# A change to a kernel

A Trainium2 kernel in raw Bass. Each change is traced through the code before it is run; then its result is given, and at the end why.

## The inputs

The reference program's inputs, by name, type and shape:

~~~text
x: float32 [3125, 256]
src: int32 [50000]
dst: int32 [50000]
edge_attr_2: float32 [50000, 2]
L0_gnn_W_forward: float32 [64, 256]
L0_gnn_W_reverse: float32 [64, 256]
L0_gnn_attn_forward: float32 [1, 4, 64]
L0_mix_Wq: float32 [4, 256, 256]
L0_mix_Wk: float32 [4, 256, 256]
L0_mix_Wv: float32 [4, 256, 256]
L0_mix_Wo: float32 [4, 256, 256]
L0_mix_bo: float32 [4, 256]
L0_mix_ln1_g: float32 [4, 256]
L0_mix_ln1_b: float32 [4, 256]
L0_mix_W1: float32 [4, 256, 1024]
L0_mix_b1: float32 [4, 1024]
L0_mix_W2: float32 [4, 1024, 256]
L0_mix_b2: float32 [4, 256]
L0_mix_ln2_g: float32 [4, 256]
L0_mix_ln2_b: float32 [4, 256]
L0_ffn_gate_w: float32 [256, 8]
L0_ffn_gate_b: float32 [8]
L0_ffn_W1: float32 [8, 256, 512]
L0_ffn_b1: float32 [8, 512]
L0_ffn_W2: float32 [8, 512, 256]
L0_ffn_b2: float32 [8, 256]
L1_gnn_weight: float32 [512, 256]
L1_gnn_bias: float32 [256]
L1_mix_w_qkv: float32 [256, 768]
L1_mix_b_qkv: float32 [768]
L1_mix_kln_g: float32 [32]
L1_mix_kln_b: float32 [32]
L1_mix_vln_g: float32 [32]
L1_mix_vln_b: float32 [32]
L1_mix_w1: float32 [256, 256]
L1_mix_b1: float32 [256]
L1_mix_w2: float32 [256, 256]
L1_mix_b2: float32 [256]
L1_ffn_Wr: float32 [256, 8]
L1_ffn_br: float32 [8]
L1_ffn_W1: float32 [8, 256, 256]
L1_ffn_b1: float32 [8, 256]
L1_ffn_g1: float32 [8, 256]
L1_ffn_be1: float32 [8, 256]
L1_ffn_m1: float32 [8, 256]
L1_ffn_v1: float32 [8, 256]
L1_ffn_W2: float32 [8, 256, 256]
L1_ffn_b2: float32 [8, 256]
L1_ffn_g2: float32 [8, 256]
L1_ffn_be2: float32 [8, 256]
L1_ffn_m2: float32 [8, 256]
L1_ffn_v2: float32 [8, 256]
L1_ffn_Wo: float32 [8, 256, 256]
L1_ffn_bo: float32 [8, 256]
~~~

## The kernel

This version passes the check below. Parts that the changes do not touch are left out, as marked.

~~~python
from contextlib import ExitStack, contextmanager
import concourse.bass as bass
from concourse import mybir
F32 = mybir.dt.float32
R32 = mybir.dt.float32r
I32 = mybir.dt.int32
ALU = mybir.AluOpType
ACT = mybir.ActivationFunctionType
AX = mybir.AxisListType
P = 128
D = 256
H = D // P
N = 3125
TP = 125
NT = N // TP
GT = 5
NG = NT // GT
TS = TP + 1
E = 50000
CH = 128
NCH = 400
RW = 100
RR = NCH // RW
CG = 10
NCG = NCH // CG
GC = CG // 2
PR = CG // 2
NPR = NCH // 2
W = 48
WS = 128
# ... lines 31 to 34 left out
TW = 2 * MF + 2 * MH
# ... lines 36 to 39 left out
    def __call__(self, instruction, by=1):
# ... lines 41 to 46 left out
    def link(self, engine, instruction):
        self(instruction)
        engine.wait_ge(self.sem, self.value)
    def join(self, engine):
        engine.wait_ge(self.sem, self.value)
# ... lines 52 to 67 left out
NE = 8
MT = 4
# ... lines 70 to 78 left out
UG = RR
UB = 2
# ... lines 81 to 87 left out
NUN = 32
# ... lines 89 to 92 left out
Y_EXP = Y_MOE + NT
# ... lines 94 to 98 left out
NGP = 60
NGA = NGR - NGP
W_KV = NGA - 2 * NG
NB_LOW = 2
LOW = NB_LOW * GT * TP
# ... lines 104 to 110 left out
Y_TAB = Y_EXP + 2 * NUN
# ... lines 112 to 118 left out
def build(nc, ctx, a, out):
    def sem(name):
        return ctx.enter_context(nc.semaphore(name))
    def sb(name, shape, dt=F32, scope=ctx):
        return scope.enter_context(nc.sbuf_tensor(name, shape, dt))
# ... lines 124 to 126 left out
    table1 = dram("table1", (N, 2 * D))
# ... lines 128 to 130 left out
    ident = sb("ident", [P, P])
    blocks = sb("blocks", [P, P])
    ones = sb("ones", [P, P])
    iota_i = sb("iota_i", [P, WS], I32)
    iota = sb("iota", [P, WS])
# ... lines 136 to 140 left out
    posT = sb("posT", [P, NCH])
    slot_i = sb("slot_i", [1, RW], I32)
    side = sb("side", [TP, 2, RW])
    rest_i = sb("rest_i", [1, 1], I32)
# ... lines 145 to 162 left out
    bnraw = sb("bnraw", [2 * 5 * NE, D], F32, s0a)
    bnp = sb("bnp", [P, 2, 5, NE * H], F32, s0a)
    bnh = sb("bnh", [P, 2, NE * H], F32, s0a)
# ... lines 166 to 186 left out
    pa = ctx.enter_context(nc.psum_tensor("pa", [P, 3, 512], F32))
    pb = ctx.enter_context(nc.psum_tensor("pb", [P, 2, 512], F32))
    pt = ctx.enter_context(nc.psum_tensor("pt", [P, 2, 512], F32))
    pg = ctx.enter_context(nc.psum_tensor("pg", [P, 1, 512], F32))
# ... lines 191 to 193 left out
    gat = sb("gat", [P, 2, GC, TW], F32, sg)
# ... lines 195 to 202 left out
    x0 = sb("x0", [TP, NT, D], F32, s1)
    src_r = sb("src_r", [RW, RR, CH], I32, s1)
    dst_r = sb("dst_r", [RW, RR, CH], I32, s1)
    attr_r = sb("attr_r", [RW, RR, CH, 2], F32, s1)
    srcf = sb("srcf", [RW, RR, CH], F32, s1)
    dstf = sb("dstf", [RW, RR, CH], F32, s1)
    relf = sb("relf", [RW, RR, CH], F32, s1)
    restf = sb("restf", [RW, RR, CH], F32, s1)
    tmpf = sb("tmpf", [RW, RR, CH], F32, s1)
    basef = sb("basef", [RW, RR // 2], F32, s1)
    rowmax = sb("rowmax", [RW, 1], F32, s1)
    restm = sb("restm", [1, 1], F32, s1)
# ... lines 215 to 228 left out
    posf = sb("posf", [RW, RR, CH], F32, s1)
    wrapf = sb("wrapf", [RW, RR, CH], F32, s1)
    row_i = sb("row_i", [P, 1], I32, s1)
    rowf = sb("rowf", [P, 1], F32, s1)
    g_base, g_slot, g_node, g_first, g_end = [sb(k, [RW, 1], F32, s1) for k in ("g_base", "g_slot", "g_node", "g_first", "g_end")]
    g_thr = sb("g_thr", [RW, NT - 1], F32, s1)
    g_cmp = sb("g_cmp", [RW, NT - 1], F32, s1)
    g_diag = sb("g_diag", [RW, RW], F32, s1)
# ... lines 237 to 364 left out
    rw = [sb(f"rw{k}", [P, H, D], R32, s7) for k in range(2)]
# ... lines 366 to 379 left out
    trow1 = sb("trow1", [TP, GT, 2, D], R32, s7k)
# ... lines 381 to 446 left out
    def edge_group(n):
        return NGP + n if n < NGA else n - NGA
# ... lines 449 to 457 stand in the diff
    C_BIAS = [C_SOFT[0] + 1 + 3 * len(HALVES[0])]
# ... lines 459 to 462 left out
    unit_banks = [[pa[:, i] for i in range(3)], [pt[:, i] for i in range(2)]]
    kv_banks = [pg[:, 0], pb[:, 1]]
    ret_banks = [pg[:, 0], pt[:, 0]]
# ... lines 466 to 469 left out
    for n in ("stage x_ld edge_ld w_ld const pool_w dve_w dve_go act_go pe_go "
              "mvr sdr hn_ready t_ps t_hi t_lo y_ps y_used row_st "
# ... lines 472 to 476 left out
              "n_st n_rs n_ap n_T n_hi n_lo h_st h_rs h_ap h_T h_hi h_lo q_sm q_T q_hi q_lo m_ps m_add "
              "kp_ps k_ev qp_ps q_ev kmax km_T km_red km_d km_go bc_ps k_sub k_corr k_exp q_sub q_exp "
              "t_acc cs_up tn_go tn_T ta_go cx_ps cx_go mo_ps mo_hi mo_lo d_ps d_add "
              "xin_ld p6_ld lg_go ex_go cw_go e_ready "
              "t1_st z_ready p7_ld kv_go sq_go kv_ready pe7 dve7 g7 "
              "ra_ld ra_used ra_oh ra_mm ra_w rb_ld rb_in rb_oh rb_mm rb_w rb_sum "
              "cwt cwg_in row_go rw0 rw1 rw2 rw3 rw4 o1_ready "
              "p9_ld f_ld0 f_ld1 f_split bn_go act9").split():
        s[n] = sem(n)
    past = {}
    for new, old, value in (("e_ld0", "wq_ld", 128), ("e_ld1", "bo_ld", 128), ("e_ld2", "wvo_ld", 128), ("e_ld3", "sm_ld", 320),
                            ("row2_st0", "row_st", 32 * NG + 16), ("row2_st1", "x_ld", 32), ("x_ld1", "p7_ld", 0), ("x_ld2", "p9_ld", 0),
                            ("x_ld3", "f_ld0", 0), ("x_ld4", "f_ld1", 0), ("be6_ld", "w_ld", 48),
                            ("tab_go", "tn_go", NL), ("acc1_0", "ta_go", NL), ("xg_ld0", "gat0", 16 * GC * NCG), ("xg_ld1", "gat1", 16 * GC * NCG),
# ... lines 491 to 496 left out
    xg = a["x"].rearrange("(g t p) d -> g p t d", g=NG, p=TP)
    og = out.rearrange("(g t p) d -> g p t d", g=NG, p=TP)
    def x_loaded(g):
        return s[f"x_ld{g}"] if g else s["x_ld"]
    def by_rows(dst, src_):
        for rows in (slice(0, 112), slice(112, TP)):
            yield dst[rows], src_[rows]
# ... lines 504 to 558 left out
    def _(sp):
# ... lines 560 to 564 left out
        part = E - full * row
        wide_ = full // 16 * 16
        srcs = src_r[:, :, :].rearrange("p r e -> p (r e)")
        dsts = dst_r[:, :, :].rearrange("p r e -> p (r e)")
        attrs = attr_r[:, :, :, :].rearrange("p r e c -> p (r e c)")
        def edge_rows(to, flat, first, n, at=0, size=row, k=1):
            sp.dma_start(to[first:first + n, at * k:(at + size) * k],
                         flat[(first * row + at) * k:((first + n - 1) * row + at + size) * k].rearrange("(p e) -> p e", p=n)
                         ).then_inc(s["edge_ld"], 16)
        def pad_rows(to, flat, k=1):
# ... lines 575 to 595 stand in the diff
            sp.dma_start(bor[:, l % 2, :], a["L0_mix_bo"][l:l + 1]).then_inc(s["bo_ld"], 16)
            sp.dma_start(b2r[:, l % 2, :], a["L0_mix_b2"][l:l + 1].to_broadcast([2, D])).then_inc(s["bo_ld"], 16)
# ... lines 598 to 612 left out
        for g in range(NG):
            sp.wait_ge(s["y_used"], g * GT + GT + 3)
            for to, of in by_rows(t0[g], trow[:, g * GT:(g + 1) * GT, :]):
                sp.dma_start(to, of).then_inc(s["row_st"], 16)
        sp.wait_ge(s["row_st"], 32 * NG + 16)
# ... lines 618 to 651 left out
        for to, of in by_rows(xin[:, :, :], a["x"].rearrange("(t p) d -> p t d", p=TP)):
# ... lines 653 to 668 left out
        for e in range(NE):
# ... lines 670 to 676 left out
            if e < NG:
                sp.wait_ge(s["hn_ready"], T_MOE + (e + 1) * GT + 1)
                for to, of in by_rows(table2.rearrange("(g t p) c -> g p t c", g=NG, p=TP)[e], gate_rows(e)[:, :, :]):
                    sp.dma_start(to, of).then_inc(s[f"row2_st{e % 2}"], 16)
        def p9(out_, in_):
            sp.dma_start(out_, in_).then_inc(s["p9_ld"], 16)
# ... lines 683 to 685 left out
        def p7(out_, in_, slow=False):
            sp.dma_start(out_, in_, allow_slow_non_contiguous=slow).then_inc(s["p7_ld"], 16)
        sp.wait_ge(s["tab_go"], past["tab_go"] + 1)
        experts = unit_experts(mybir.EngineType.SP)
        def up_weights(u):
            if u >= 3:
                sp.wait_ge(s["up_ps"], F_MOE + (u - 2) * MT)
# ... lines 693 to 696 left out
        for u in range(NUN):
# ... lines 698 to 702 left out
            if u == 0:
# ... lines 704 to 708 left out
                for n, part in enumerate("gb"):
                    of = a[f"L1_mix_kln_{part}"]
                    for b in range(P // AD):
                        p7(kcol[b * AD:(b + 1) * AD, n:n + 1], of.rearrange("(p o) -> p o", o=1), True)
# ... lines 713 to 715 left out
                p7(mraw[:, 0:H, :], a["L1_mix_w1"].rearrange("(h p) n -> p h n", p=P))
                p7(mraw[:, H:2 * H, :], a["L1_mix_w2"].rearrange("(h p) n -> p h n", p=P))
# ... lines 718 to 727 stand in the diff
        def expert_loads(w):
            if w:
                sp.wait_ge(s["f_split"], w)
# ... lines 731 to 733 left out
        def store_half(b):
            for g in HALVES[b]:
                sp.wait_ge(s["y_used"], 3 + y_unit(max(m for m in range(NM) if UNIT_LIST[m][1] == g)) + SUB[1][1])
                for to, of in by_rows(og[g], z[:, g * GT:(g + 1) * GT, :]):
                    sp.dma_start(to, of).then_inc(s["out_st"], 16)
        sp.wait_ge(s["dve7"], 3)
        expert_loads(0)
        sp.wait_ge(s["const"], 6)
# ... lines 742 to 752 left out
    def _(pool):
        me = Tally(s["pool_w"])
        nc.gpsimd.memset(dst_r[96:RW, :, :], -1).then_inc(s["const"], 1)
        pool.wait_ge(s["const"], 1)
# ... lines 757 to 763 left out
        me(nc.gpsimd.affine_select(out=ident[:, :], in_=ident[:, :], compare_op=ALU.not_equal, fill=1.0,
                                   base=0, pattern=[[-1, P]], channel_multiplier=1))
        bl = blocks[:, :].rearrange("p (b e) -> p b e", e=32)
        me(nc.gpsimd.affine_select(out=bl, in_=bl, compare_op=ALU.is_ge, fill=0.0,
                                   base=0, pattern=[[-32, 4], [0, 32]], channel_multiplier=1))
        me.join(pool)
        me(nc.gpsimd.affine_select(out=bl, in_=bl, compare_op=ALU.is_ge, fill=0.0,
                                   base=31, pattern=[[32, 4], [0, 32]], channel_multiplier=-1))
# ... lines 772 to 774 left out
        pool.nop().then_inc(s["const"], 1)
        for g in range(NG):
            tiles = slice(g * GT, (g + 1) * GT)
            pool.wait_ge(s["mvr"], g + 1)
            me.link(pool, nc.gpsimd.tensor_tensor(x_rs[:, tiles], x_ve[:, tiles], x_half[:, :], ALU.pow))
            nc.gpsimd.tensor_tensor(x_nr[:, tiles], x_nm[:, tiles], x_rs[:, tiles], ALU.mult).then_inc(s["sdr"], 1)
        stage_end(pool, 1)
# ... lines 782 to 787 stand in the diff
                                        ).then_inc(s[f"gat{i % 2}"], 16)
        def n_root(l, g, part):
# ... lines 790 to 792 left out
            me.link(pool, nc.gpsimd.tensor_tensor(n_rs[:, j], n_ve[:, j], mhalf[:, j], ALU.pow))
# ... lines 794 to 804 left out
        pool.nop().then_inc(s["const"], 1)
# ... lines 806 to 808 left out
        for part in range(2):
# ... lines 810 to 841 left out
        nc.gpsimd.memset(acc[:, 0:2, :], 0.0).then_inc(s["const"], 1)
        ones_column(0)
        ones_column(1)
        def weigh_hots(n):
# ... lines 846 to 848 left out
            for at in (slice(0, 4), slice(4, CG)):
                cols = slice(n * CG + at.start, n * CG + at.stop)
# ... lines 851 to 867 left out
        me(nc.gpsimd.affine_select(out=tri[:, :, :], in_=tri[:, :, :], compare_op=ALU.is_ge, fill=0.0,
                                   base=-1, pattern=[[1, NE], [-1, NE]], channel_multiplier=0))
        me(nc.gpsimd.affine_select(out=um[:, :], in_=um[:, :], compare_op=ALU.is_ge, fill=0.0,
                                   base=-1, pattern=[[1, TP]], channel_multiplier=-1))
        me.join(pool)
        pool.nop().then_inc(s["const"], 1)
# ... lines 874 to 878 left out
        for u in range(NUN):
            if u >= 2:
                pool.wait_ge(s["xg_T"], past["xg_T"] + u - 1)
            for i in range(2):
# ... lines 883 to 888 stand in the diff
            if t >= 4:
                pool.wait_ge(s["cg_used"], past["cg_used"] + t - 3)
            for k in range(2):
# ... lines 892 to 901 stand in the diff
                for c in range(UC):
                    pool.indirect_dma_start(out=x_rows[:, 0, c, :].bitcast(F32), out_offset=None, in_=table1,
# ... lines 904 to 906 left out
        def fetch_groups(groups):
# ... lines 908 to 914 stand in the diff
                                            ).then_inc(s[f"rw{n % UB}"], 16)
        def out_root(h):
            t = TILES[h]
            pool.wait_ge(s["sq_go"], 2 * NT + h + 1)
            nc.gpsimd.tensor_tensor(ssr[:, t:t + 1], ss[:, t:t + 1], w_half[:, :], ALU.pow).then_inc(s["row_go"], 1)
        def row_root(h):
            t = TILES[h]
            pool.wait_ge(s["mvr"], Q_FFN1 + h + 1)
            me.link(pool, nc.gpsimd.tensor_tensor(w_rs[:, t:t + 1], w_ve[:, t:t + 1], w_half[:, :], ALU.pow))
            nc.gpsimd.tensor_tensor(w_nr[:, t:t + 1], w_nm[:, t:t + 1], w_rs[:, t:t + 1], ALU.mult).then_inc(s["sdr"], 1)
        def head_roots(first, end):
            for n in range(first, end + 2):
                if n - 2 >= first:
# ... lines 928 to 934 stand in the diff
            me(nc.gpsimd.memset(b[:, :, :], 0.0))
        me(nc.gpsimd.memset(w_half[:, :], -0.5))
        me.join(pool)
        pool.nop().then_inc(s["const"], 1)
        head_roots(0, NTA)
        fetch_groups(range(NGA + UB, NGR))
# ... lines 941 to 943 left out
    def _(pe):
# ... lines 945 to 954 left out
        def y_product(y, k, j, rhs, cols=D, free=1):
            pe.wait_ge(s["y_used"], y + free)
# ... lines 957 to 961 left out
        pe.nop().then_inc(s["act_used"], 4)
        pe.nop().then_inc(s["t_ps"], GT)
        pe.wait_ge(s["const"], 2)
        pe.wait_ge(s["w_ld"], 48)
        for w in range(2):
            for h in range(H):
                nc.tensor.transpose(pb[:, 0, (w * H + h) * MF:(w * H + h + 1) * MF],
                                    wfr[:, w, h * P:(h + 1) * P], ident[0:MF, 0:MF])
        nc.tensor.transpose(pb[0:MF, 1, 0:MH], att[:, :], ident[0:MH, 0:MH]).then_inc(s["pe_go"], 1)
        pe.wait_ge(s["dve_go"], 1)
        for w in range(2):
            for h in range(H):
# ... lines 974 to 991 stand in the diff
                pe.wait_ge(s["t_hi"], t + 1)
                pe.wait_ge(s["t_lo"], t + 1)
            for h in range(H):
                last = nc.tensor.transpose(pt[:, t % 2, h * P:h * P + TP], z[:, t, h * P:(h + 1) * P], ident[0:TP, 0:TP])
            last.then_inc(s["t_ps"], 1)
        turn_rows(0)
        for t in range(NT):
# ... lines 999 to 1001 left out
            pe.wait_ge(s["y_used"], t + 1)
# ... lines 1003 to 1008 stand in the diff
            for k in range(parts):
                last = hi_lo_products(pb[:, f % 2, 0:n], lambda l: lhs(l, k), lambda r: rhs(r, k), k == 0, k == parts - 1)
            return last.then_inc(s["up_ps"], 1)
        def down(F, f, tiles, rhs, first, last, banks=unit_banks[0]):
# ... lines 1013 to 1265 left out
        nc.tensor.transpose(pb[0:MH, 0, 0:P], hmax[:, :], ident[:, :]).then_inc(s["pe_go"], 1)
        pe.wait_ge(s["dve_go"], 6 + RR)
        nc.tensor.matmul(pb[:, 1, 0:MH], ones[0:MH, :], hd4[:, :], start=True, stop=True).then_inc(s["pe_go"], 1)
# ... lines 1269 to 1305 left out
        pe.wait_ge(s["const"], 5)
# ... lines 1307 to 1313 left out
        def tile_logits(n):
            g, j = divmod(n, GT)
            pe.wait_ge(s["t_hi"], T_MOE + n + 3)
            if g >= 2 and j == 0:
                pe.wait_ge(s["y_used"], Y_MOE + (g - 1) * GT + 3)
# ... lines 1319 to 1326 left out
        pe.wait_ge(s["dve_go"], 8 + RR)
        nc.tensor.matmul(pa[0:TP, 0, 0:NT * NE], um[:, :], sel[:, :, :].rearrange("p t e -> p (t e)"), start=True, stop=True)
        nc.tensor.matmul(pa[:, 1, 0:NT * NE], ones[0:TP, :], sel[:, :, :].rearrange("p t e -> p (t e)"), start=True, stop=True).then_inc(s["pe_go"], 1)
        for g in range(NG):
            pe.wait_ge(s["dve_go"], 9 + RR + g)
# ... lines 1332 to 1335 left out
            last.then_inc(s["pe_go"], 1)
# ... lines 1337 to 1354 left out
        def expert_down(u, f):
            F = F_MOE + u * MT + f
# ... lines 1357 to 1359 left out
            for i in range(2):
                mm = nc.tensor.matmul(y_banks[u % 2][i][:, 0:D], hid[:, f, i * P:(i + 1) * P],
                                      e2[:, expert_of(experts, u), f, :].rearrange("p o d -> p (o d)"), start=f == 0, stop=f == MT - 1)
# ... lines 1363 to 1368 stand in the diff
        experts = unit_experts(mybir.EngineType.PE)
        for b in range(4):
# ... lines 1371 to 1375 left out
        for n in range(NUN * MT):
            u, f = divmod(n, MT)
            if n + 1 < NUN * MT:
# ... lines 1379 to 1389 stand in the diff
            pe.wait_ge(s["t_hi"], n + 1)
            pe.wait_ge(s["t_lo"], n + 1)
            for h in range(H):
                last = nc.tensor.transpose(pt[:, t % 2, h * P:h * P + TP], hn[:, t % GT, h * P:(h + 1) * P], ident[0:TP, 0:TP])
            last.then_inc(s["t_ps"], 1)
        def table_product(t):
            pe.wait_ge(s["t_lo"], T_L1 + t + 3)
            pe.wait_ge(s["y_used"], Y_TAB + t + 1)
# ... lines 1398 to 1415 left out
        def group_sums(n, to):
            pe.wait_ge(*rows_landed(n))
# ... lines 1418 to 1427 left out
        def kv_product(t, k):
            pe.wait_ge(s["y_used"], Y_L1 + 2 * t + k + 1)
# ... lines 1430 to 1433 left out
        def kv_sums(t):
            pe.wait_ge(s["kv_ready"], t + 1)
# ... lines 1436 to 1439 left out
            nc.tensor.matmul(v_bank[:, 0:D].rearrange("p (h c) -> p h c", h=H), ones[0:TP, :], kv[:, 4 * j + 2:4 * j + 4, 0:P], **at
                             ).then_inc(s["g7"], 1)
        for _ in range(6):
            nc.tensor.matmul(pb[:, 1, 0:P], ones[:, :], ones[:, :], start=True, stop=True)
        pe.wait_ge(s["dve7"], 1)
# ... lines 1445 to 1607 left out
    def _(act):
# ... lines 1609 to 1763 left out
        for part in range(2):
# ... lines 1765 to 1802 left out
        nc.scalar.activation(ex[:, 0, 0:1], ones[:, 0:1], ACT.Exp).then_inc(s["act_go"], 1)
# ... lines 1804 to 1806 left out
        act.wait_ge(s["dve_go"], 7 + RR)
# ... lines 1808 to 1834 left out
        nc.scalar.activation(hid[:, 0, 0:1], ones[:, 0:1], ACT.Gelu).then_inc(s["act_go"], 1)
# ... lines 1836 to 1843 left out
        act.nop().then_inc(s["f_hi"], NUN * MT)
# ... lines 1845 to 1853 left out
        def row_upper(t):
            act.wait_ge(s["t_ps"], GT + T_L1 + t + 1)
            nc.scalar.activation(xT[0][:, t // GT, :, t % GT * TS:t % GT * TS + TP],
# ... lines 1857 to 1864 stand in the diff
            t = g * GT
            act.wait_ge(s["row_go"], g + 1)
# ... lines 1867 to 1879 left out
            row_upper(t + 4)
            if g + 1 < NG:
# ... lines 1882 to 1888 stand in the diff
                act.wait_ge(s["y_used"], Y_L1 + 2 * n + 5)
                nc.scalar.activation(kvq[:, j, :, :].rearrange("p k (h c) -> p (k h) c", h=H), kv[:, 4 * j:4 * j + 4, 0:P], ACT.Square
                                     ).then_inc(s["sq_go"], 1)
                nc.scalar.activation(z[:, n, :], z[:, n, :], ACT.Identity, bias=r7[:, 1, n:n + 1], scale=r7[:, 2, n:n + 1]).then_inc(s["z_ready"], 1)
            if n:
                act.wait_ge(s["kv_go"], n)
                nc.scalar.activation(kvm[:, (n - 1) % GT, :], kvm[:, (n - 1) % GT, :], ACT.Sqrt).then_inc(s["sq_go"], 1)
        def unit_hidden(F, f, to, n, func, bias, scale=1.0, free=None):
# ... lines 1897 to 1924 left out
        for part in range(2):
# ... lines 1926 to 1970 left out
        act.wait_ge(s["bn_go"], 3)
# ... lines 1972 to 1987 left out
    def _(dve):
        me = Tally(s["dve_w"])
# ... lines 1990 to 2000 left out
        def norm_apply(q, t0, src):
            dve.wait_ge(s["sdr"], q + 1)
            me.link(dve, nc.vector.reciprocal(rstd[:, :], sd[:, :]))
            for j in range(GT):
                dve.wait_ge(s["t_ps"], t0 + j + 1)
                nc.vector.tensor_scalar(hn[:, j, :], src(j), mv[:, j, 0:1], rstd[:, j:j + 1],
                                        ALU.subtract, ALU.mult).then_inc(s["hn_ready"], 1)
# ... lines 2008 to 2010 left out
        def lower(t, j):
            dve.wait_ge(s["t_hi"], t + 3)
            nc.vector.tensor_tensor(hT[1][:, :, j, 0:TP],
                                    pt[:, j % 2, 0:H * P].rearrange("p (h c) -> p h c", h=H)[:, :, 0:TP],
                                    hT[0][:, :, j, 0:TP], ALU.subtract).then_inc(s["t_lo"], 1)
        dve.nop().then_inc(s["hn_ready"], 1)
        for n in ("row_st", "t1_st"):
            dve.nop().then_inc(s[n], 16)
        dve.nop().then_inc(s["g7"], 1)
        dve.nop().then_inc(s["t_lo"], 2)
        dve.nop().then_inc(s["f_lo"], 2)
        dve.nop().then_inc(s["y_used"], 3)
        dve.wait_ge(s["pe_go"], 1)
        nc.vector.tensor_copy(attT[:, :], pb[0:MF, 1, 0:MH]).then_inc(s["dve_go"], 1)
# ... lines 2025 to 2027 left out
        dve.wait_ge(s["pe_go"], 2)
# ... lines 2029 to 2034 left out
        nc.vector.tensor_tensor(wcat[1][:, :, :], wcf[:, :, :], wcat[0][:, :, :], ALU.subtract).then_inc(s["dve_go"], 1)
        def x_stats(g):
            tiles = range(g * GT, (g + 1) * GT)
            dve.wait_ge(x_loaded(g), 32)
            for t in tiles:
                me(nc.vector.bn_stats(x_bn[:, t, :], x0[:, t, :]))
            me.join(dve)
            for t in tiles:
                me(nc.vector.bn_aggr(x_mv[:, t, :], x_bn[:, t, :]))
            me.join(dve)
            of = slice(g * GT, (g + 1) * GT)
# ... lines 2046 to 2107 stand in the diff
            dve.wait_ge(s["t_hi"], t + 3)
# ... lines 2109 to 2114 stand in the diff
            return part.rearrange("p o d -> p (o d)") if n == 1 else part
# ... lines 2116 to 2118 left out
        def lower_f(F, f, n):
            dve.wait_ge(s["f_hi"], F + 3)
            nc.vector.tensor_tensor(act_[1][:, f % 4, 0:n], gf[:, f % 2, 0:n], act_[0][:, f % 4, 0:n],
                                    ALU.subtract).then_inc(s["f_lo"], 1)
        def add_y(y, k, out_ap, in_ap, F=None):
            if F is None:
                dve.wait_ge(s["y_ps"], y + 1)
            else:
                dve.wait_ge(s["act_used"], F + 5)
                dve.nop().then_inc(s["y_ps"], 1)
            nc.vector.tensor_tensor(out_ap, pa[0:TP, k, 0:D], in_ap, ALU.add).then_inc(s["y_used"], 1)
# ... lines 2130 to 2139 left out
        dve.wait_ge(s["const"], 3)
# ... lines 2141 to 2427 left out
        for part in range(2):
# ... lines 2429 to 2500 left out
        nc.vector.tensor_reduce(hmax[:, :], hpart[:, :, :].rearrange("p k h -> p h k"), AX.X, ALU.max).then_inc(s["dve_go"], 1)
        dve.wait_ge(s["pe_go"], 4 + RR)
        me.link(dve, nc.vector.tensor_reduce(hm4[:, :], pb[0:MH, 0, 0:P], AX.X, ALU.max))
        nc.vector.tensor_tensor(hd4[:, :], ident[0:MH, 0:MH], hm4[:, 0:1].to_broadcast([MH, MH]), ALU.mult).then_inc(s["dve_go"], 1)
        dve.wait_ge(s["pe_go"], 5 + RR)
        nc.vector.scalar_tensor_tensor(hmb[:, :], pb[:, 1, 0:MH], -1.0, ones[:, 0:MH], ALU.mult, ALU.mult).then_inc(s["dve_go"], 1)
# ... lines 2507 to 2668 left out
        nc.vector.tensor_tensor(sel[:, :, :], fs[0:TP, 0], fs[0:TP, 1], ALU.add).then_inc(s["dve_go"], 1)
# ... lines 2670 to 2706 left out
        for g in range(NG):
            if g == 2:
                experts_of_units()
            if g >= 2:
                dve.wait_ge(s["pe_go"], 5 + RR + g)
# ... lines 2712 to 2718 left out
            nc.vector.tensor_tensor(oha[:, g % 2], oha[:, g % 2],
                                    idf[:, tiles].unsqueeze(1).unsqueeze(3).to_broadcast(hot_a), ALU.mult).then_inc(s["dve_go"], 1)
# ... lines 2721 to 2726 left out
        dve.wait_ge(s["pe_go"], 11 + RR)
        dve.wait_ge(s["tab_go"], past["tab_go"] + 1)
        nc.vector.tensor_copy(tabi[:, :], pg[:, 0, 0:2 * NUN]).then_inc(s["tab_go"], 1)
        experts = unit_experts(mybir.EngineType.DVE)
        def x_keep(u):
            dve.wait_ge(s["xg_T"], past["xg_T"] + u + 1)
            if u >= 2:
                dve.wait_ge(s["up_ps"], F_MOE + (u - 1) * MT)
            nc.vector.tensor_copy(xtT[:, u % 2], pt[:, u % 2, :].rearrange("p (k n) -> p k n", k=H)).then_inc(s["xg_up"], 1)
        def keep_y(u):
            for i in range(2):
                if i == 0:
                    dve.wait_ge(s["y_ps"], Y_EXP + 2 * u + 1)
                else:
                    dve.wait_ge(s["act_used"], F_MOE + u * MT + MT + 4)
                    dve.nop().then_inc(s["y_ps"], 1)
# ... lines 2743 to 2752 left out
        def centre_weights(h):
# ... lines 2754 to 2756 left out
            me.link(dve, nc.vector.tensor_reduce(means, w4, AX.X, ALU.add))
# ... lines 2758 to 2760 left out
        def split_weights(h):
            w3 = qw[:, h, :].rearrange("p (a x) -> p a x", x=3 * AD)
            for k in range(2):
# ... lines 2764 to 2769 stand in the diff
            if u + 2 < NUN:
                x_keep(u + 2)
            if u == 8:
                dve.wait_ge(s["p7_ld"], 32 + 16 * 25)
# ... lines 2774 to 2776 left out
            if u in (11, 12):
                split_weights(u - 11)
# ... lines 2779 to 2788 stand in the diff
        for k in range(2):
            me(nc.vector.memset(xT[k][:, :, :, :].rearrange("p g h (t c) -> p (g h t) c", c=TS)[:, :, TP:TS].bitcast(F32), 0.0))
        def lower_rows(t):
            dve.wait_ge(s["t_hi"], T_L1 + t + 3)
            at = slice(t % GT * TS, t % GT * TS + TP)
            nc.vector.tensor_tensor(xT[1][:, t // GT, :, at], pt[:, t % 2, 0:H * P].rearrange("p (h c) -> p h c", h=H)[:, :, 0:TP],
                                    xT[0][:, t // GT, :, at], ALU.subtract).then_inc(s["t_lo"], 1)
        def table_lower(t):
            dve.wait_ge(s["tr_hi"], past["tr_hi"] + t + 1)
            nc.vector.tensor_tensor(trow1[:, t % GT, 1, :], pa[0:TP, t % 3, 0:D], trow1[:, t % GT, 0, :], ALU.subtract).then_inc(s["y_used"], 1)
# ... lines 2799 to 2832 left out
        def one_hots1(n):
            if n < NGR:
                at = edge_group(n) * UG
                nc.vector.tensor_tensor(oh1[:, n % UB], iota[:, 0:TP].unsqueeze(1).to_broadcast([P, UG, TP]),
                                        posT[:, at:at + UG].unsqueeze(2).to_broadcast([P, UG, TP]), ALU.is_equal).then_inc(s["o1_ready"], 1)
# ... lines 2838 to 2848 left out
        def add_group(n, sums, last=None):
# ... lines 2850 to 2909 left out
            nc.vector.tensor_scalar(kvm[:, j, :], kvm[:, j, :], 1.0 / AD, EPS, ALU.mult, ALU.add).then_inc(s["kv_go"], 1)
# ... lines 2911 to 2919 left out
        nc.vector.tensor_copy(qT[:, :, :], pt[:, :, 0:D]).then_inc(s["dve7"], 1)
# ... lines 2921 to 3017 left out
        for part in range(2):
# ... lines 3019 to 3116 left out
~~~

## The check

Each version is built for the chip and then run in the instruction-level simulator with its race detector on. The run must end, and the outputs must be finite and agree with the reference within bounds. A version can fail by a data race, a semaphore race, a deadlock, NaN or inf, wrong values, a read of memory that it has not written, or a refusal by the build. The simulator fills memory that was never written with NaN and refuses most reads of bytes that still belong to an earlier tile. The race detector takes semaphore waits and drains, with what follows from them, as order. Queue order serves between TensorE's matmuls and transposes, except in the row-tile case below; on another engine it does not order a compute instruction's write after an earlier compute instruction's read, whatever the distance. It also counts as data races, when nothing orders them, two engines on one PSUM bank and 32-partition quadrant, reads included; two matmuls from different row tiles of one tiling mode into one bank and quadrant; and two Pool instructions in which different Q7 cores both read or both write the same 16 partitions, the cores being counted from each operand's start partition. A wait on an engine's compute instruction covers its earlier compute instructions. Most reads of SBUF or PSUM bytes last written under another tensor's name are refused, padding included.

## Change 1, to the kernel above

~~~diff
--- before.py
+++ after.py
@@ -449,9 +449,9 @@
     def burst(m):
         k = NGA + m // 4 * 5 + m % 4
         return range(k, k + (2 if m % 4 == 3 else 1)) if m < NMA else range(0)
-    def rows_landed(n):
+    def rows_landed(n, blocks=UG):
         b = n % UB
-        return s[f"rw{b}"], 16 * UG * (n // UB + 1) + len(range(b, NT, 4)) * 32
+        return s[f"rw{b}"], 16 * UG * (n // UB) + 16 * blocks + len(range(b, NT, 4)) * 32
     def groups_added(n):
         return NPR + PR + 2 * n
     C_SOFT = [len(HALVES[0]) + 1]
@@ -575,21 +575,26 @@
             sp.dma_start(to[full:full + 1, part * k:row * k], flat[0:(row - part) * k].rearrange("(p e) -> p e", p=1)).then_inc(s["edge_ld"], 16)
             sp.dma_start(to[full + 1:RW, :], flat[0:(RW - full - 1) * row * k].rearrange("(p e) -> p e", e=row * k)).then_inc(s["edge_ld"], 16)
         flat_attr = a["edge_attr_2"].rearrange("e c -> (e c)")
+        def x_rows_load(g):
+            for to, of in by_rows(x0[:, g * GT:(g + 1) * GT, :], xg[g]):
+                sp.dma_start(to, of).then_inc(x_loaded(g), 16)
+        x_rows_load(0)
         edge_rows(dsts, a["dst"], 0, wide_)
         edge_rows(srcs, a["src"], 0, wide_)
-        edge_rows(attrs, flat_attr, 0, wide_, k=2)
+        x_rows_load(1)
         sp.wait_ge(s["const"], 1)
         edge_rows(dsts, a["dst"], wide_, full - wide_)
         edge_rows(dsts, a["dst"], full, 1, 0, part)
         edge_rows(srcs, a["src"], wide_, full - wide_)
         edge_rows(srcs, a["src"], full, 1, 0, part)
         pad_rows(srcs, a["src"])
+        x_rows_load(2)
+        edge_rows(attrs, flat_attr, 0, wide_, k=2)
         edge_rows(attrs, flat_attr, wide_, full - wide_, k=2)
         edge_rows(attrs, flat_attr, full, 1, 0, part, k=2)
         pad_rows(attrs, flat_attr, 2)
-        for g in range(NG):
-            for to, of in by_rows(x0[:, g * GT:(g + 1) * GT, :], xg[g]):
-                sp.dma_start(to, of).then_inc(x_loaded(g), 16)
+        for g in range(3, NG):
+            x_rows_load(g)
         def layer_loads(l):
             sp.dma_start(wqkr[:, :, 0:D], a["L0_mix_Wq"][l].rearrange("(h p) n -> p h n", p=P)).then_inc(s["wq_ld"], 16)
             sp.dma_start(wqkr[:, :, D:2 * D], a["L0_mix_Wk"][l].rearrange("(h p) n -> p h n", p=P)).then_inc(s["wq_ld"], 16)
@@ -718,10 +723,9 @@
                 p7(mb1[:, :], a["L1_mix_b1"].rearrange("(h p) -> p h", p=P), True)
         p7(bs2[:, 0, :], a["L1_mix_b2"].rearrange("(o n) -> o n", o=1).to_broadcast([TP, D]))
         p7(bs2[:, 1, :], a["L1_gnn_bias"].rearrange("(o n) -> o n", o=1).to_broadcast([TP, D]))
-        for g in range(NG):
-            sp.wait_ge(s["y_used"], 3 + Y_TAB + (g + 1) * GT)
-            for to, of in by_rows(table1.rearrange("(g t p) c -> g p t c", g=NG, p=TP)[g],
-                                  trow1[:, :, :, :].rearrange("p t k d -> p t (k d)").bitcast(F32)):
+        for t in range(NT):
+            sp.wait_ge(s["y_used"], 3 + Y_TAB + t + 1)
+            for to, of in by_rows(table1[t * TP:(t + 1) * TP], trow1[:, t % GT, :, :].rearrange("p k d -> p (k d)").bitcast(F32)):
                 sp.dma_start(to, of).then_inc(s["t1_st"], 16)
         p9(gwf[:, :, :], a["L1_ffn_Wr"].rearrange("(h p) e -> p h e", p=P))
         p9(lgb[:, :], a["L1_ffn_br"].rearrange("(o e) -> o e", o=1).to_broadcast([TP, NE]))
@@ -782,6 +786,8 @@
         def fetch(i):
             if i >= 2:
                 pool.wait_ge(s["msg_ready"], i - 1)
+            if i >= 1:
+                pool.wait_ge(s[f"gat{(i - 1) % 2}"], 16 * GC * ((i - 1) // 2 + 1))
             for c in range(GC):
                 pool.indirect_dma_start(out=gat[:, i % 2, c, :], out_offset=None, in_=table0,
                                         in_offset=bass.IndirectOffsetOnAxis(ap=srcT[:, i * GC + c:i * GC + c + 1], axis=0)
@@ -883,6 +889,9 @@
                 pool.indirect_dma_start(out=xtok[:, u % 2 * 2 + i, :], out_offset=None, in_=table2,
                                         in_offset=bass.IndirectOffsetOnAxis(ap=tabi[:, 2 * u + i:2 * u + i + 1], axis=0)
                                         ).then_inc(s[f"xg_ld{u % 2}"], 16)
+            if u == 4:
+                pool.wait_ge(s["bn_go"], 1)
+                nc.gpsimd.tensor_tensor(bnp[:, :, 3, :], bnp[:, :, 3, :], bnh[:, :, :], ALU.pow).then_inc(s["bn_go"], 1)
         for i in range(2):
             pool.wait_ge(s[f"yo_st{i}"], past[f"yo_st{i}"] + 16 * NUN)
         for t in range(NT):
@@ -892,10 +901,8 @@
                 pool.indirect_dma_start(out=cg_rows(t, k), out_offset=None, in_=yslots,
                                         in_offset=bass.IndirectOffsetOnAxis(ap=si[:, k * NT + t:k * NT + t + 1], axis=0)
                                         ).then_inc(s[f"cg_ld{t % 4}"], 16)
-        pool.wait_ge(s["bn_go"], 1)
-        nc.gpsimd.tensor_tensor(bnp[:, :, 3, :], bnp[:, :, 3, :], bnh[:, :, :], ALU.pow).then_inc(s["bn_go"], 1)
         with pool.If(rest_flag(pool) == 1):
-            pool.wait_ge(s["t1_st"], 32 * NG + 16)
+            pool.wait_ge(s["t1_st"], 32 * NT + 16)
             with pool.Fori(0, NU) as n:
                 pool.wait_ge(s["rb_in"], n + 1)
                 settle(pool)
@@ -908,7 +915,11 @@
             for n in groups:
                 if n >= UB:
                     pool.wait_ge(s["win_ps"], NPR + n - UB + 1)
+                if n:
+                    pool.wait_ge(*rows_landed(n - 1, 3))
                 for c in range(UG):
+                    if c == 2:
+                        pool.wait_ge(*rows_landed(n, 1))
                     at = edge_group(n) * UG + c
                     pool.indirect_dma_start(out=x_rows[:, n % UB, c, :].bitcast(F32), out_offset=None, in_=table1,
                                             in_offset=bass.IndirectOffsetOnAxis(ap=srcT[:, at:at + 1], axis=0)
@@ -928,7 +939,7 @@
                     row_root(n - 2)
                 if n < end:
                     out_root(n)
-        pool.wait_ge(s["t1_st"], 32 * NG + 16)
+        pool.wait_ge(s["t1_st"], 32 * NT + 16)
         fetch_groups(range(NGA + UB))
         pool.wait_ge(s["act_used"], F_FFN1 + 4)
         for b in be5:
@@ -974,18 +985,18 @@
                 last = nc.tensor.matmul(pb[:, 1, 8 + (w * H + h) * MH:8 + (w * H + h + 1) * MH],
                                         wfr[:, w, h * P:(h + 1) * P], attT[:, :], start=True, stop=True)
         last.then_inc(s["pe_go"], 1)
-        pe.wait_ge(s["dve_go"], 3)
-        for r in range(RR):
+        def turn_edges(r):
             pe.wait_ge(s["dve_go"], 3 + r)
             for k, rows in enumerate((srcf[:, r], relf[:, r], restf[:, r], attr_r[:, r, :, 0])):
                 nc.tensor.transpose(pb[:, 0, k * RW:(k + 1) * RW], rows, ident[0:RW, 0:RW])
             nc.tensor.transpose(pb[:, 1, 0:RW], attr_r[:, r, :, 1], ident[0:RW, 0:RW])
             nc.tensor.transpose(pb[:, 1, 256:256 + RW], posf[:, r], ident[0:RW, 0:RW])
             nc.tensor.transpose(pb[0:1, 1, P:P + RW], basef[:, r // 2:r // 2 + 1], ident[0:RW, 0:RW]).then_inc(s["pe_go"], 1)
-        pe.wait_ge(s["dve_go"], 3 + RR)
-        nc.tensor.matmul(pg[0:TP, 0, 0:RW], ones[0:RW, 0:TP], g_diag[:, :], start=True, stop=True)
-        nc.tensor.transpose(pg[0:1, 0, P:P + RW], g_slot[:, :], ident[0:RW, 0:RW])
-        nc.tensor.transpose(pb[0:1, 1, 256:256 + RW], rowmax[:, :], ident[0:RW, 0:RW]).then_inc(s["pe_go"], 1)
+        def turn_bases():
+            pe.wait_ge(s["dve_go"], 3 + RR)
+            nc.tensor.matmul(pg[0:TP, 0, 0:RW], ones[0:RW, 0:TP], g_diag[:, :], start=True, stop=True)
+            nc.tensor.transpose(pg[0:1, 0, P:P + RW], g_slot[:, :], ident[0:RW, 0:RW])
+            nc.tensor.transpose(pb[0:1, 1, 256:256 + RW], rowmax[:, :], ident[0:RW, 0:RW]).then_inc(s["pe_go"], 1)
         def turn_rows(t):
             pe.wait_ge(s["hn_ready"], t + 2)
             if t >= 2:
@@ -1003,6 +1014,10 @@
             for h in range(H):
                 last = hi_lo_products(pa[0:TP, t % 3, 0:TW], lambda l: hT[l][:, h, t % GT, 0:TP], lambda r: wcat[r][:, h, :], h == 0, h == H - 1)
             last.then_inc(s["y_ps"], 1)
+            if t in (10, 12, 14, 16):
+                turn_edges((t - 10) // 2)
+            if t == 18:
+                turn_bases()
         stage_end(pe, 1)
         def up(F, f, n, lhs, rhs, parts=H):
             pe.wait_ge(s["gf_done"], F + 1)
@@ -1363,6 +1378,11 @@
                 if f == MT - 1 and i == 0:
                     mm.then_inc(s["y_ps"], 1)
             mm.then_inc(s["act_used"], 1)
+        def turn_norms():
+            pe.wait_ge(s["p9_ld"], 32 + 16 * 10)
+            for h in range(H):
+                last = nc.tensor.transpose(pa[:, 2, h * P:h * P + 2 * 5 * NE], bnraw[:, h * P:(h + 1) * P], ident[0:2 * 5 * NE, 0:2 * 5 * NE])
+            last.then_inc(s["pe_go"], 1)
         for _ in range(12):
             nc.tensor.matmul(pb[:, 0, 0:P], ones[:, :], ones[:, :], start=True, stop=True)
         pe.wait_ge(s["tab_go"], past["tab_go"] + 1)
@@ -1379,11 +1399,11 @@
                 expert_up(*divmod(n + 1, MT))
             if f == 2 and u + 2 < NUN:
                 x_turn(u + 2)
+            if n == 1:
+                turn_norms()
+            if n == MT:
+                pe.wait_ge(s["bn_go"], 1)
             expert_down(u, f)
-        pe.wait_ge(s["p9_ld"], 32 + 16 * 10)
-        for h in range(H):
-            last = nc.tensor.transpose(pb[:, 0, h * P:h * P + 2 * 5 * NE], bnraw[:, h * P:(h + 1) * P], ident[0:2 * 5 * NE, 0:2 * 5 * NE])
-        last.then_inc(s["pe_go"], 1)
         def turn_row(t):
             n = T_L1 + t
             pe.wait_ge(s["hn_ready"], n + 2)
@@ -1857,8 +1877,8 @@
                                  pt[:, t % 2, 0:H * P].rearrange("p (h c) -> p h c", h=H)[:, :, 0:TP], ACT.Copy).then_inc(s["t_hi"], 1)
         def table_upper(t):
             act.wait_ge(s["y_ps"], Y_TAB + t + 1)
-            if t % GT == 0 and t:
-                act.wait_ge(s["t1_st"], t // GT * 32 + 16)
+            if t >= GT:
+                act.wait_ge(s["t1_st"], 32 * (t - GT + 1) + 16)
             nc.scalar.activation(trow1[:, t % GT, 0, :], pa[0:TP, t % 3, 0:D], ACT.Copy).then_inc(s["tr_hi"], 1)
         root(Q_ROWS)
         for g in range(NG):
@@ -1882,7 +1902,7 @@
                 root(g + 1 + Q_ROWS)
             table_upper(t + 3)
             table_upper(t + 4)
-        act.wait_ge(s["t1_st"], 32 * NG + 16)
+        act.wait_ge(s["t1_st"], 32 * NT + 16)
         for n in range(NT + 1):
             if n < NT:
                 j = n % GT
@@ -2046,62 +2066,75 @@
             me(nc.vector.tensor_scalar(x_nm[:, of], x_mv[:, of, 0], -1.0, None, ALU.mult))
             me.join(dve)
             nc.vector.tensor_scalar(x_ve[:, of], x_mv[:, of, 1], EPS, None, ALU.add).then_inc(s["mvr"], 1)
-        dve.wait_ge(s["edge_ld"], 16 * 13)
-        dve.wait_ge(s["const"], 2)
-        me(nc.vector.tensor_copy(iota[:, :], iota_i[:, :]))
-        me(nc.vector.tensor_copy(rowf[:, :], row_i[:, :]))
-        me(nc.vector.tensor_copy(srcf[:, :, :], src_r[:, :, :]))
-        me.link(dve, nc.vector.tensor_copy(dstf[:, :, :], dst_r[:, :, :]))
-        me.link(dve, nc.vector.tensor_scalar(basef[:, :], dstf[:, 0:RR:2, 0], 0.0, float(N - 1), ALU.max, ALU.min))
-        me.link(dve, nc.vector.tensor_scalar(g_base[:, :], dstf[:, 0, 0:1], 0.0, float(N - 1), ALU.max, ALU.min))
-        me(nc.vector.tensor_scalar(g_thr[:, :], iota[0:RW, 1:NT], float(TP), None, ALU.mult))
-        me.link(dve, nc.vector.tensor_scalar(g_base[0:NGP, :], g_base[0:NGP, :], float(LOW - TP), None, ALU.min))
-        me.link(dve, nc.vector.tensor_tensor(g_cmp[:, :], g_base[:, :].to_broadcast([RW, NT - 1]), g_thr[:, :], ALU.is_ge))
-        me.link(dve, nc.vector.tensor_reduce(g_slot[:, :], g_cmp[:, :], AX.X, ALU.add))
-        me.link(dve, nc.vector.tensor_scalar(g_node[:, :], g_slot[:, :], float(TP), None, ALU.mult))
-        me.link(dve, nc.vector.tensor_tensor(g_first[:, :], g_base[:, :], g_node[:, :], ALU.subtract))
-        me(nc.vector.tensor_scalar(g_end[:, :], g_first[:, :], float(TP), None, ALU.add))
-        me(nc.vector.tensor_scalar(g_diag[:, :], ident[0:RW, 0:RW], g_first[:, 0:1], None, ALU.mult))
-        me(nc.vector.tensor_tensor(relf[:, :, :].rearrange("p (a b) e -> p a (b e)", b=2),
-                                   dstf[:, :, :].rearrange("p (a b) e -> p a (b e)", b=2),
-                                   basef[:, :].unsqueeze(2).to_broadcast([RW, RR // 2, 2 * CH]), ALU.subtract))
-        me.link(dve, nc.vector.tensor_scalar(posf[:, :, :], dstf[:, :, :], g_node[:, 0:1], None, ALU.subtract))
         def flat(x):
             return x[:, :, :].rearrange("p r e -> p (r e)")
-        me.link(dve, nc.vector.tensor_scalar(tmpf[:, :, :], relf[:, :, :], 0.0, None, ALU.is_lt))
-        me.link(dve, nc.vector.scalar_tensor_tensor(flat(restf), flat(relf), float(W), flat(tmpf), ALU.is_ge, ALU.max))
-        me.link(dve, nc.vector.scalar_tensor_tensor(flat(tmpf), flat(posf), g_first[:, 0:1], flat(restf), ALU.is_lt, ALU.max))
-        me(nc.vector.tensor_scalar(wrapf[:, :, :], posf[:, :, :], float(TP), -float(TP), ALU.is_ge, ALU.mult))
-        me.link(dve, nc.vector.scalar_tensor_tensor(flat(restf), flat(posf), g_end[:, 0:1], flat(tmpf), ALU.is_ge, ALU.max))
-        me(nc.vector.tensor_scalar(tmpf[:, :, :], restf[:, :, :], -1.0, 1.0, ALU.mult, ALU.add))
-        me.link(dve, nc.vector.tensor_tensor(posf[:, :, :], posf[:, :, :], wrapf[:, :, :], ALU.add))
-        me(nc.vector.scalar_tensor_tensor(flat(relf), flat(relf), 1.0, flat(tmpf), ALU.add, ALU.mult))
-        me.link(dve, nc.vector.scalar_tensor_tensor(flat(posf), flat(posf), 1.0, flat(tmpf), ALU.add, ALU.mult))
-        me.link(dve, nc.vector.scalar_tensor_tensor(flat(restf), flat(dstf), 1.0, flat(restf), ALU.add, ALU.mult))
-        me.link(dve, nc.vector.tensor_scalar(restf[:, :, :], restf[:, :, :], -1.0, None, ALU.add))
-        me.link(dve, nc.vector.tensor_scalar(tmpf[:, :, :], restf[:, :, :], float(N) - 0.5, None, ALU.is_lt))
-        me.link(dve, nc.vector.tensor_tensor(tmpf[:, :, :], tmpf[:, :, :], restf[:, :, :], ALU.mult))
-        me(nc.vector.tensor_reduce(rowmax[:, :], tmpf[:, :, :].rearrange("p r e -> p (r e)"), AX.X, ALU.max))
-        me.join(dve)
-        nc.vector.tensor_scalar(rowmax[:, :], rowmax[:, :], -1.0, 1.0, ALU.max, ALU.add).then_inc(s["dve_go"], 1)
-        for r in range(RR):
-            if r in (0, 2):
-                x_stats(r // 2)
+        def edge_floats():
+            dve.wait_ge(s["edge_ld"], 16 * 13)
+            me(nc.vector.tensor_copy(srcf[:, :, :], src_r[:, :, :]))
+            me.link(dve, nc.vector.tensor_copy(dstf[:, :, :], dst_r[:, :, :]))
+        def edge_bases():
+            me(nc.vector.tensor_scalar(basef[:, :], dstf[:, 0:RR:2, 0], 0.0, float(N - 1), ALU.max, ALU.min))
+            me.link(dve, nc.vector.tensor_scalar(g_base[:, :], dstf[:, 0, 0:1], 0.0, float(N - 1), ALU.max, ALU.min))
+            me(nc.vector.tensor_scalar(g_thr[:, :], iota[0:RW, 1:NT], float(TP), None, ALU.mult))
+            me.link(dve, nc.vector.tensor_scalar(g_base[0:NGP, :], g_base[0:NGP, :], float(LOW - TP), None, ALU.min))
+            me.link(dve, nc.vector.tensor_tensor(g_cmp[:, :], g_base[:, :].to_broadcast([RW, NT - 1]), g_thr[:, :], ALU.is_ge))
+            me.link(dve, nc.vector.tensor_reduce(g_slot[:, :], g_cmp[:, :], AX.X, ALU.add))
+            me.link(dve, nc.vector.tensor_scalar(g_node[:, :], g_slot[:, :], float(TP), None, ALU.mult))
+            me.link(dve, nc.vector.tensor_tensor(g_first[:, :], g_base[:, :], g_node[:, :], ALU.subtract))
+            me(nc.vector.tensor_scalar(g_end[:, :], g_first[:, :], float(TP), None, ALU.add))
+            me(nc.vector.tensor_scalar(g_diag[:, :], ident[0:RW, 0:RW], g_first[:, 0:1], None, ALU.mult))
+        def edge_places():
+            me(nc.vector.tensor_tensor(relf[:, :, :].rearrange("p (a b) e -> p a (b e)", b=2),
+                                       dstf[:, :, :].rearrange("p (a b) e -> p a (b e)", b=2),
+                                       basef[:, :].unsqueeze(2).to_broadcast([RW, RR // 2, 2 * CH]), ALU.subtract))
+            me.link(dve, nc.vector.tensor_scalar(posf[:, :, :], dstf[:, :, :], g_node[:, 0:1], None, ALU.subtract))
+        def edge_outside(part):
+            if part == 0:
+                me.link(dve, nc.vector.tensor_scalar(tmpf[:, :, :], relf[:, :, :], 0.0, None, ALU.is_lt))
+                me.link(dve, nc.vector.scalar_tensor_tensor(flat(restf), flat(relf), float(W), flat(tmpf), ALU.is_ge, ALU.max))
+            else:
+                me(nc.vector.tensor_scalar(wrapf[:, :, :], posf[:, :, :], float(TP), -float(TP), ALU.is_ge, ALU.mult))
+                me.link(dve, nc.vector.scalar_tensor_tensor(flat(tmpf), flat(posf), g_first[:, 0:1], flat(restf), ALU.is_lt, ALU.max))
+                me.link(dve, nc.vector.scalar_tensor_tensor(flat(restf), flat(posf), g_end[:, 0:1], flat(tmpf), ALU.is_ge, ALU.max))
+        def edge_inside(part):
+            if part == 0:
+                me(nc.vector.tensor_scalar(tmpf[:, :, :], restf[:, :, :], -1.0, 1.0, ALU.mult, ALU.add))
+                me.link(dve, nc.vector.tensor_tensor(posf[:, :, :], posf[:, :, :], wrapf[:, :, :], ALU.add))
+            else:
+                me(nc.vector.scalar_tensor_tensor(flat(relf), flat(relf), 1.0, flat(tmpf), ALU.add, ALU.mult))
+                me.link(dve, nc.vector.scalar_tensor_tensor(flat(posf), flat(posf), 1.0, flat(tmpf), ALU.add, ALU.mult))
+        def edge_rest(part):
+            if part == 0:
+                me.link(dve, nc.vector.scalar_tensor_tensor(flat(restf), flat(dstf), 1.0, flat(restf), ALU.add, ALU.mult))
+                me.link(dve, nc.vector.tensor_scalar(restf[:, :, :], restf[:, :, :], -1.0, None, ALU.add))
+            else:
+                me.link(dve, nc.vector.tensor_scalar(tmpf[:, :, :], restf[:, :, :], float(N) - 0.5, None, ALU.is_lt))
+                me.link(dve, nc.vector.tensor_tensor(tmpf[:, :, :], tmpf[:, :, :], restf[:, :, :], ALU.mult))
+        def edge_flag():
+            me.link(dve, nc.vector.tensor_reduce(rowmax[:, :], flat(tmpf), AX.X, ALU.max))
+            nc.vector.tensor_scalar(rowmax[:, :], rowmax[:, :], -1.0, 1.0, ALU.max, ALU.add).then_inc(s["dve_go"], 1)
+        def edge_columns(r):
             dve.wait_ge(s["pe_go"], 3 + r)
             cols = slice(r, NCH, RR)
             me(nc.vector.tensor_copy(srcT[:, cols], pb[:, 0, 0:RW]))
             me(nc.vector.tensor_scalar(relT[:, cols], pb[:, 0, RW:2 * RW], -1.0, None, ALU.add))
-            me(nc.vector.tensor_scalar(posT[:, cols], pb[:, 1, 256:256 + RW], -1.0, None, ALU.add))
             me(nc.vector.tensor_copy(restT[:, cols], pb[:, 0, 2 * RW:3 * RW]))
             me(nc.vector.tensor_copy(dirT[:, 0, cols], pb[:, 0, 3 * RW:4 * RW]))
             me(nc.vector.tensor_copy(dirT[:, 1, cols], pb[:, 1, 0:RW]))
+            me(nc.vector.tensor_scalar(posT[:, cols], pb[:, 1, 256:256 + RW], -1.0, None, ALU.add))
             nc.vector.tensor_copy(base_i[:, r // 2:NPR:RR // 2], pb[0:1, 1, P:P + RW]).then_inc(s["dve_go"], 1)
-        dve.wait_ge(s["pe_go"], 3 + RR)
-        me(nc.vector.tensor_scalar(side[:, 0, :], pg[0:TP, 0, 0:RW], rowf[0:TP, 0:1], None, ALU.is_gt))
-        me(nc.vector.tensor_copy(slot_i[:, :], pg[0:1, 0, P:P + RW]))
-        me.link(dve, nc.vector.tensor_reduce(restm[:, :], pb[0:1, 1, 256:256 + RW], AX.X, ALU.max))
-        me.link(dve, nc.vector.tensor_scalar(side[:, 1, :], side[:, 0, :], -1.0, 1.0, ALU.mult, ALU.add))
-        nc.vector.tensor_scalar(rest_i[:, :], restm[:, :], 0.5, None, ALU.is_gt).then_inc(s["dve_go"], 1)
+        def edge_sides():
+            dve.wait_ge(s["pe_go"], 3 + RR)
+            me(nc.vector.tensor_scalar(side[:, 0, :], pg[0:TP, 0, 0:RW], rowf[0:TP, 0:1], None, ALU.is_gt))
+            me(nc.vector.tensor_copy(slot_i[:, :], pg[0:1, 0, P:P + RW]))
+            me.link(dve, nc.vector.tensor_reduce(restm[:, :], pb[0:1, 1, 256:256 + RW], AX.X, ALU.max))
+            me.link(dve, nc.vector.tensor_scalar(side[:, 1, :], side[:, 0, :], -1.0, 1.0, ALU.mult, ALU.add))
+            nc.vector.tensor_scalar(rest_i[:, :], restm[:, :], 0.5, None, ALU.is_gt).then_inc(s["dve_go"], 1)
+        dve.wait_ge(s["const"], 2)
+        me(nc.vector.tensor_copy(iota[:, :], iota_i[:, :]))
+        me(nc.vector.tensor_copy(rowf[:, :], row_i[:, :]))
+        x_stats(0)
+        x_stats(1)
         for t in range(NT):
             if t % GT == 0 and t // GT + 2 < NG:
                 x_stats(t // GT + 2)
@@ -2109,6 +2142,24 @@
             nc.vector.tensor_tensor(hT[1][:, :, t % GT, 0:TP],
                                     pt[:, t % 2, 0:H * P].rearrange("p (h c) -> p h c", h=H)[:, :, 0:TP],
                                     hT[0][:, :, t % GT, 0:TP], ALU.subtract).then_inc(s["t_lo"], 1)
+            if t == 1:
+                edge_floats()
+            if t == 2:
+                edge_bases()
+            if t == 3:
+                edge_places()
+            if t in (4, 5):
+                edge_outside(t - 4)
+            if t in (6, 7):
+                edge_inside(t - 6)
+            if t in (8, 9):
+                edge_rest(t - 8)
+            if t == 10:
+                edge_flag()
+            if t in (12, 14, 16, 18):
+                edge_columns((t - 12) // 2)
+            if t == 20:
+                edge_sides()
         stage_end(dve, 1)
         def zt(t, n=1):
             part = z[:, t:t + n, :] if isinstance(t, int) else z[:, bass.ds(t, n), :]
@@ -2764,6 +2815,10 @@
                 split([w[:, h, k, :].rearrange("p (a c) -> p a c", c=AD) for w in kvw], w3[:, :, (k + 1) * AD:(k + 2) * AD])
         x_keep(0)
         x_keep(1)
+        dve.wait_ge(s["pe_go"], 12 + RR)
+        me.link(dve, nc.vector.tensor_copy(bnp[:, :, :, :].rearrange("p n k (e h) -> p (n k) e h", h=H),
+                                           pa[:, 2, 0:H * P].rearrange("p (h c) -> p h c", h=H)[:, :, 0:2 * 5 * NE].rearrange("p h (a e) -> p a e h", e=NE)))
+        nc.vector.tensor_scalar(bnp[:, :, 3, :], bnp[:, :, 3, :], 1e-3, None, ALU.add).then_inc(s["bn_go"], 1)
         for u in range(NUN):
             if u:
                 keep_y(u - 1)
@@ -2779,10 +2834,6 @@
             if u in (13, 14):
                 split([w[:, u - 13, :] for w in awx], aw[:, u - 13, :])
         keep_y(NUN - 1)
-        dve.wait_ge(s["pe_go"], 12 + RR)
-        me.link(dve, nc.vector.tensor_copy(bnp[:, :, :, :].rearrange("p n k (e h) -> p (n k) e h", h=H),
-                                           pb[:, 0, 0:H * P].rearrange("p (h c) -> p h c", h=H)[:, :, 0:2 * 5 * NE].rearrange("p h (a e) -> p a e h", e=NE)))
-        nc.vector.tensor_scalar(bnp[:, :, 3, :], bnp[:, :, 3, :], 1e-3, None, ALU.add).then_inc(s["bn_go"], 1)
         dve.nop().then_inc(s["f_lo"], NUN * MT)
         dve.nop().then_inc(s["y_used"], 2 * NUN)
         dve.nop().then_inc(s["t_lo"], NT)
~~~

### Trace

1. Hunks in order.
- `rows_landed` gains `blocks`; it touches sems rw0/rw1.
- SP: x loads interleaved with edge loads (x_ld*, edge_ld).
- SP: table1 stored per tile from `trow1` (t1_st, 50 stores instead of 10).
- Pool `fetch`: a wait on the other gat semaphore.
- Pool: the `bnp` pow moves to u == 4 (bn_go); the t1_st limits become `32 * NT + 16`.
- Pool `fetch_groups`: two waits through `rows_landed`.
- PE: edge transposes move inside the row loop (pb, pg, dve_go, pe_go).
- PE: `turn_norms` at n == 1 into `pa[:, 2]`, with a bn_go wait at n == MT.
- ACT: `table_upper` waits per tile on t1_st.
- DVE: the edge arithmetic becomes functions called between tiles; the `bnp` copy moves before the unit loop.

2. SP loads. Does `edge_ld` still reach 16*13? There are wide loads of dst, src and attr (3); dst and src remainders (4); the src pad (2, as printed in `pad_rows`); attr remainders (2); the attr pad (2). That makes 13, so DVE waits for the full total. Each x group keeps its own semaphore at 32. SP's `const` wait needs only Pool's first memset, so no cycle forms.

3. DVE edge arithmetic. `iota` and `rowf` are written after `const >= 2`, and the `me.link` calls in `edge_floats` cover them before `edge_bases` reads `iota`. The first `me` in `edge_bases` has `dstf` behind a link. `wrapf` is issued with plain `me`, and two links follow before `posf + wrapf`. In `edge_inside(0)`, `tmpf` is issued with `me` and the following link waits for the tally's total. `edge_inside(1)` closes `relf` the same way. `edge_rest` is linked throughout, and `edge_flag` links its reduction before the last in-place step on `rowmax`.

4. PE against DVE counters. Could the interleaving deadlock? `edge_flag`, at DVE t=10, makes dve_go 3; PE's `turn_edges(0)` after product 10 waits for 3. DVE reaches it after lower(10), which product 10 needs anyway. `turn_edges(0)` gives pe_go 3, for which `edge_columns(0)` waits at DVE t=12; the latter gives dve_go 4, for which `turn_edges(1)` waits at PE t=12. The tile-12 transposes are issued before that. Last: `edge_columns(3)` at t=18 gives 7, `turn_bases` waits for 3+RR=7 and gives pe_go 7, and `edge_sides` takes it at t=20. Each transpose set overwrites pb only after the previous DVE read has signalled, so bank sharing is ordered. Row products use pa and pt.

5. `turn_norms`. Its output is `pa[:, 2]`, columns 0-79 and 128-207, within one bank. It gives pe_go 12+RR; DVE waits for that after x_keep(0) and x_keep(1), then gives bn_go 1. PE waits for bn_go 1 at n=4 before unit 1's down products, while unit 0's first steps need no later DVE work in the printed lines. Pool waits for bn_go 1 at u=4, so its in-place pow follows the DVE write. The line defining `y_banks` is left out, so bank 2's freedom during unit 0 is not shown; the n == MT wait is consistent with unit 1 being its first user.

6. `fetch`. For i=1 the wait is gat0 >= 16*5*1, the full total of fetch 0; for i=2 it is gat1 >= 80. The next fetch on either semaphore is issued only later, in program order behind that wait. Each count can be met one way only.

7. `table_upper`, the reuse of `trow1`. Five slots, `t % GT`. DVE raises t1_st by 16 at the start. The old code waited at t=5 for 48, the sum of everything issued until then: group 1's stores could not start, since they needed table_lower(5..9), which stand behind that wait. The new SP loop has
`sp.wait_ge(s["y_used"], 3 + Y_TAB + t + 1)`
and then two stores, each `.then_inc(s["t1_st"], 16)`. It never waits for an earlier store. When ACT reaches t=5, table_lower of tiles 0 to 4 may all be done, so up to ten stores can be in flight. ACT's line is
`act.wait_ge(s["t1_st"], 32 * (t - GT + 1) + 16)`, 48 at t=5.

8. Can increments other than tile 0's two make 48? Yes: 16 from the nop, 16 from tile 0's 112-row store and 16 from tile 1's, while tile 0's second store is still running. ACT would then overwrite `trow1[:, 0, 0, :]` under that store. Does the common SP queue close this? The Trainium skill's DMA page says that completion is not FIFO per issuing engine, and that two in-flight DMAs sharing one semaphore can satisfy a count early: one semaphore per in-flight slot is needed. Nothing printed limits SP to one tile in flight. At t=10 the wait is 208, with tiles 6 to 9 possibly in flight beside tile 5; at t=24 it is 656, tiles 20 to 23 beside 19. The wait is ambiguous nearly throughout. The later waits for 32*25+16=816 are full totals and sound.

9. `fetch_groups`. For n=0, c=2 the wait is `rows_landed(0, 1)`, base + 16 on rw0, with c=0 and c=1 both issued: either DMA can supply the 16. For n=1, `rows_landed(0, 3)` asks for base + 48 while four DMAs (64) are issued, so any three can meet it. At n=2 the c=2 wait is base + 64 + 16, again one of two. No buffer reuse hangs on these counts, and consumers still wait for the default of four blocks, but they remain waits that different increments meet.

10. Weighing. The edge reordering, the norm move and the gat wait close on the printed lines, apart from the hidden bank list. The partial counts on t1_st, and later on rw0/rw1, do not. The t1_st one comes first. It also leaves a possible overwrite of `trow1` unordered, but the ambiguity belongs to the wait itself, so a semaphore race is the expected first report. A pass would require the detector to take same-queue DMA completions as ordered, which the skill contradicts.

Verdict before the run: it fails with a semaphore race (chance of passing: 21 in 100).

### Result

The version failed with a semaphore race.

~~~text
SemaphoreRace: Activation (I-29696) waits for semaphore $215 t1_st >= 48, which can be met by SP (I-854) (incremented it to 32), SP (I-855) (incremented it to 48) and also by SP (I-866) (incremented it to 160), SP (I-867) (incremented it to 176): on hardware the wait may pass after either.
~~~

## Trying a fix

Step 8 found it: Activation I-29696 is the t=5 wait for 48, due from I-854 and I-855; I-866 and I-867, tile 4's stores, may be in flight too. SP must land each tile's pair before the next. Step 9's rw0/rw1 counts must become totals of all issued.

~~~diff
--- before.py
+++ after.py
@@ -726,4 +726,5 @@
         for t in range(NT):
             sp.wait_ge(s["y_used"], 3 + Y_TAB + t + 1)
+            sp.wait_ge(s["t1_st"], 32 * t + 16)
             for to, of in by_rows(table1[t * TP:(t + 1) * TP], trow1[:, t % GT, :, :].rearrange("p k d -> p (k d)").bitcast(F32)):
                 sp.dma_start(to, of).then_inc(s["t1_st"], 16)
@@ -917,8 +918,8 @@
                     pool.wait_ge(s["win_ps"], NPR + n - UB + 1)
                 if n:
-                    pool.wait_ge(*rows_landed(n - 1, 3))
+                    pool.wait_ge(*rows_landed(n - 1))
                 for c in range(UG):
                     if c == 2:
-                        pool.wait_ge(*rows_landed(n, 1))
+                        pool.wait_ge(*rows_landed(n, 2))
                     at = edge_group(n) * UG + c
                     pool.indirect_dma_start(out=x_rows[:, n % UB, c, :].bitcast(F32), out_offset=None, in_=table1,
~~~

Tile t's stores now start only after 32 * t + 16, so Activation's 48 has one pair of sources and slots stay reusable per tile. Pool's waits count every fetch issued on rw0 or rw1. The new waits depend only on DMAs already issued and the early nop, so no cycle forms. What remains is a fault hidden so far: the free state of pa bank 2 at turn_norms, or left-out readers of t1_st. Chance of passing: 70 in 100.

The patched version passed the check.

The run confirms that the count at each `t1_st` wait now has one set of sources; it was not run on a chip. The patch adds more order than needed: two "must" claims are too strong, since a separate semaphore per `trow1` slot would serve for the stores, and dropping Pool's added waits would serve for the fetches. It gives up overlap between tiles' stores, and some overlap between Pool's fetches. The `rw0`/`rw1` edits were not tested alone.

## Why change 1 failed

The deciding rule is in the message and on the Trainium skill's DMA page: completion is not FIFO per issuing engine, so an intermediate count shared by several DMAs in flight names none of them.

Before the change, ACT's value at each wait, `t // GT * 32 + 16`, was the total issued, because the next group's stores needed work behind that wait.

A chip could be harmed too: ACT may overwrite a `trow1` slot that a store is still reading, corrupting `table1` (not run).

The trace in hindsight. Steps 7 and 8 decided it, and recounting confirms 208 at t=10, 656 at t=24 and 816 at the end.

Step 5 left `y_banks` open because its line is not printed; the patched version leaves `turn_norms` as it was and passed, which settles it for the check only.

Step 9's partial counts on rw0/rw1 are full totals of the fetches issued in the patched version: four blocks of group n - 1, and two blocks of group n at c=2. The message does not reach the earlier waits, so whether the check would refuse them was not run.

To carry over. When DMA stores are split into smaller pieces sharing one semaphore, list the increments that each wait is meant to count, and look for others that are ordered neither after the wait nor after the counted ones. If there are any, the count no longer names the intended store. A semaphore for each buffer slot removes them, and so does an issuer that waits for the earlier stores before it issues the next. With that second form more stores may be issued than the wait counts, as at t=10 in the patched version, and the wait is still sound.
